# A change to a kernel

A Trainium2 kernel in raw Bass. Each change is traced through the code before it is run; then its result is given, and at the end why.

## The inputs

The reference program's inputs, by name, type and shape:

~~~text
x: float32 [64, 128, 128]
ctx_512: float32 [64, 120, 64]
L0_xattn_Wq: float32 [128, 128]
L0_xattn_Wkv: float32 [256, 64]
L0_xattn_Wo: float32 [128, 128]
L0_ffn_Wr: float32 [8, 128]
L0_ffn_br: float32 [8]
L0_ffn_W1: float32 [8, 512, 128]
L0_ffn_b1: float32 [8, 512]
L0_ffn_W2: float32 [8, 128, 512]
L0_ffn_b2: float32 [8, 128]
L1_xattn_ln1_g: float32 [128]
L1_xattn_ln1_b: float32 [128]
L1_xattn_ln2_g: float32 [128]
L1_xattn_ln2_b: float32 [128]
L1_xattn_a1_wq: float32 [16, 128, 32]
L1_xattn_a1_wk: float32 [16, 128, 32]
L1_xattn_a1_wv: float32 [16, 128, 32]
L1_xattn_a1_li1_w: float32 [512, 128]
L1_xattn_a1_li1_b: float32 [128]
L1_xattn_a1_lnx_g: float32 [128]
L1_xattn_a1_lnx_b: float32 [128]
L1_xattn_a1_lny_g: float32 [128]
L1_xattn_a1_lny_b: float32 [128]
L1_xattn_a1_ln3_g: float32 [128]
L1_xattn_a1_ln3_b: float32 [128]
L1_xattn_a1_li2_w: float32 [128, 512]
L1_xattn_a1_li2_b: float32 [512]
L1_xattn_a1_li3_w: float32 [512, 128]
L1_xattn_a1_li3_b: float32 [128]
L1_xattn_a2_wq: float32 [16, 128, 32]
L1_xattn_a2_wk: float32 [16, 64, 32]
L1_xattn_a2_wv: float32 [16, 64, 32]
L1_xattn_a2_li1_w: float32 [512, 128]
L1_xattn_a2_li1_b: float32 [128]
L1_xattn_a2_lnx_g: float32 [128]
L1_xattn_a2_lnx_b: float32 [128]
L1_xattn_a2_lny_g: float32 [64]
L1_xattn_a2_lny_b: float32 [64]
L1_xattn_a2_ln3_g: float32 [128]
L1_xattn_a2_ln3_b: float32 [128]
L1_xattn_a2_li2_w: float32 [128, 512]
L1_xattn_a2_li2_b: float32 [512]
L1_xattn_a2_li3_w: float32 [512, 128]
L1_xattn_a2_li3_b: float32 [128]
L1_ffn_router_w: float32 [128, 64]
L1_ffn_w1: float32 [64, 128, 128]
L1_ffn_w2: float32 [64, 64, 128]
~~~

## The kernel

This version passes the check below. Parts that the changes do not touch are left out, as marked.

~~~python
import concourse.bass as bass
from concourse import mybir
from contextlib import ExitStack
F32 = mybir.dt.float32
BF16 = mybir.dt.bfloat16
I32 = mybir.dt.int32
U32 = mybir.dt.uint32
ALU = mybir.AluOpType
ACT = mybir.ActivationFunctionType
AX = mybir.AxisListType
P = 128
TOK = 128
CTX = 120
LAT = 64
HEADS = 16
# ... lines 16 to 21 stand in the diff
EPS = 1e-5
def positive(n):
    return not isinstance(n, int) or n > 0
# ... lines 25 to 31 left out
def build_program(nc, t, out, NB=64):
    NTOK = NB * TOK
    TILES0 = NB + E0
# ... lines 35 to 39 left out
    xs_d = nc.dram_tensor("xs_d", (SLOTS0, P), F32).ap()
    y0_d = nc.dram_tensor("y0_d", (NTOK, P), F32).ap()
    list0_d = nc.dram_tensor("list0_d", (SLOTS0, 1), I32).ap()
# ... lines 43 to 46 left out
    with ctx:
        def sb(name, shape, dt=F32):
            return ctx.enter_context(nc.sbuf_tensor(name, shape, dt))
        def sem(name):
            return ctx.enter_context(nc.semaphore(name))
        xres = sb("xres", [P, NB, P])
        ctx_sb = sb("ctx_sb", [CTX, NB, LAT])
        pover = sb("pover", [P, NB, E1])
        big = sb("big", [P, 12288])
# ... lines 56 to 62 left out
        cst_i = sb("cst_i", [P, CSTI_WIDTH], I32)
        ident = cst[:, 0:128]
# ... lines 65 to 69 left out
        tilenum = cst[0:1, 238:238 + TILES0]
        dimcol = cst[:, 318:446].rearrange("p (g m) -> p g m", g=NG)
        kone = cst[:, 446:450]
# ... lines 73 to 85 stand in the diff
        wq, wk, wv, li1, li2, li3 = ([sb(f"{n}{a}", [P, 512]) for a in (1, 2)]
                                     for n in ("wq", "wk", "wv", "li1", "li2", "li3"))
        b2c = [sb(f"b2c{a}", [P, 4]) for a in (1, 2)]
        li1b, li3b, g_ln, b_ln = ([sb(f"{n}{a}", [P, P]) for a in (1, 2)]
                                  for n in ("li1b", "li3b", "g_ln", "b_ln"))
# ... lines 91 to 97 stand in the diff
        pTm = sb("pTm", [P, 2, 512])
        rd = sb("rd", [P, HEADS])
        rdx = sb("rdx", [P, 2 * P])
        rS = sb("rS", [P, 512])
        oT = sb("oT", [P, 2, 512])
# ... lines 103 to 108 left out
        denT = sb("denT", [P, 512])
# ... lines 110 to 112 left out
        shared = sb("shared", [P, 1024])
        xxb = shared[:, 0:512].rearrange("p (u d) -> p u d", d=P)
# ... lines 115 to 121 stand in the diff
        z3T = sb("z3T", [P, P])
        xnS = sb("xnS", [P, 2, P])
        xnT = sb("xnT", [P, P])
        st_h, st_x, st_c, st_3, st_n = (sb(n, [P, 10]) for n in
                                        ("st_h", "st_x", "st_c", "st_3", "st_n"))
        lg = sb("lg", [P, E1])
        v8 = sb("v8", [P, 8])
        i8 = sb("i8", [P, 8], U32)
# ... lines 130 to 138 left out
        mask_b = sb("mask_b", [P, E1], BF16)
        mask_f = sb("mask_f", [P, E1])
        count0 = sb("count0", [P, E0])
        count1 = sb("count1", [P, E1])
        pos = sb("pos", [P, E1])
        posw = sb("posw", [P, E1])
# ... lines 145 to 150 stand in the diff
        RING = 8
        RC = 8
        ids = denT[:, 0:TILES0].bitcast(I32)
# ... lines 154 to 167 left out
        etile_i = sb("etile_i", [1, TILES0], I32)
        base_i = sb("base_i", [1, TILES0], I32)
        filled_i = sb("filled_i", [1, E0], I32)
# ... lines 171 to 177 stand in the diff
        nm_part = [nm.rearrange("p (g k) -> p g k", g=NG)[:, :, 4 * k:4 * k + 4] for k in range(3)]
        nm_up = nm.bitcast(BF16).rearrange("p (k o) -> p k o", o=2)[:, :, 1]
        nm_upper = [nm_up.rearrange("p (g k) -> p g k", g=NG)[:, :, 4 * k:4 * k + 4] for k in range(2)]
# ... lines 181 to 193 left out
        bank += [ctx.enter_context(nc.psum_tensor(f"bank{i}", [P, 512], F32)) for i in range(4, 8)]
        obank, dbank = bank[4], bank[5]
        m0, m1 = bank[6], bank[7]
# ... lines 197 to 201 left out
        s_made = sem("s_made")
        s_init = sem("s_init")
        s_c0 = sem("s_c0")
# ... lines 205 to 211 stand in the diff
        s_scoreT, s_pexp, s_pmask = sem("s_scoreT"), sem("s_pexp"), sem("s_pmask")
        s_den, s_denT = sem("s_den"), sem("s_denT")
        s_val, s_oTb = sem("s_val"), sem("s_oTb")
        s_hvar, s_hrstd = sem("s_hvar"), sem("s_hrstd")
        s_xvar, s_xrstd = sem("s_xvar"), sem("s_xrstd")
        s_csix, s_cvar, s_crstd = sem("s_csix"), sem("s_cvar"), sem("s_crstd")
        s_hadd, s_nadd, s_cadd = sem("s_hadd"), sem("s_nadd"), sem("s_cadd")
# ... lines 219 to 227 left out
        s_li1 = sem("s_li1")
# ... lines 229 to 238 left out
        s_nvar, s_nrstd = sem("s_nvar"), sem("s_nrstd")
        s_xn, s_xnt, s_xnT = sem("s_xn"), sem("s_xnt"), sem("s_xnT")
        s_lgps = sem("s_lgps")
        s_lg = sem("s_lg")
# ... lines 243 to 245 left out
        s_cum = sem("s_cum")
# ... lines 247 to 253 stand in the diff
        s_ids = [sem(f"s_ids{k}") for k in range(RING)]
        s_g = [sem(f"s_g{k}") for k in range(RING)]
        s_gt, s_gT = sem("s_gt"), sem("s_gT")
        s_hps, s_h = sem("s_hps"), sem("s_h")
# ... lines 258 to 263 stand in the diff
        s_sil = sem("s_sil")
# ... lines 265 to 273 left out
        NINIT = -(-(SLOTS0 // P) // P)
        class Work:
# ... lines 276 to 282 left out
            def n(self, each, k=0):
                return self.i * (self.per * each) + ((self.base + self.off) * each + k)
# ... lines 285 to 290 left out
            def pair(self, each):
                return self.i * each + self.first // 2 * each
# ... lines 293 to 322 left out
        def slot_uses(i, k, d):
            return i + (k - d) // RING
        block = ctx.enter_context(nc.Block())
        @block.sync
        def _(sp):
# ... lines 328 to 381 left out
            def half_a(at):
# ... lines 383 to 389 left out
                if u:
                    sp.dma_start(c_rows[u.batch], zeros4).then_inc(s_c0, 16)
# ... lines 392 to 403 left out
            for e in range(E0):
                at = sp.value_load(filled_i[0:1, e:e + 1], min_val=0, max_val=E0 * REGION0)
# ... lines 406 to 413 stand in the diff
                j = i * RING + k
                at = sp.value_load(base_i[0:1, bass.ds(j, 1)], min_val=0, max_val=SLOTS0 - P)
                if positive(n := i * 32):
                    sp.wait_ge(s_ids[k], n)
                    sp.nop(nofuse=True)
                sp.dma_start(ids[:, j:j + 1], list0_d[bass.ds(at, P), :]).then_inc(s_ids[k], 16)
                if positive(n := j + 1 - RING):
                    sp.wait_ge(s_gt, n)
                    sp.nop(nofuse=True)
# ... lines 423 to 429 stand in the diff
                if y and y.a == 0:
                    if positive(n := y.b(1, -1)):
                        sp.wait_ge(s_x2, n)
                        sp.nop(nofuse=True)
                    sp.dma_start(yb[:, y.bs, :], y0_d[bass.ds(y.batch * P, P), :])\
                        .then_inc(s_y0[y.bs], 16)
# ... lines 436 to 441 left out
            for s in range(2):
# ... lines 443 to 449 stand in the diff
                load_rows1(j)
# ... lines 451 to 459 left out
                sp.wait_ge(s_yld[k], 16 * (E1 // RING))
# ... lines 461 to 467 stand in the diff
                    sp.wait_ge(s_cs, n)
                    sp.nop(nofuse=True)
                sp.dma_start(cb[k].rearrange("p (k d) -> p k d", k=TOPK),
                             c_v4[bass.ds((i * RC + k) * P, P), :, :]).then_inc(s_cld[k], 16)
# ... lines 472 to 488 left out
        def _(pe):
            mm, tr = nc.tensor.matmul, nc.tensor.transpose
            def router_logits(v, b, w, n):
                pe.wait_ge(s_xnT, v.gb(1, 1))
                mm(b[:, 0:n], xnT[:, :], w[:, :], start=True, stop=True).then_inc(s_lgps, 1)
            def router_counts(v, b, n):
                pe.wait_ge(s_mask, v.gb(1, 1))
                mm(b[:, 0:n], ltri[:, :], mask_b[:, 0:n], start=True, stop=True)
                mm(b[:, n:2 * n], onesb[:, :], mask_b[:, 0:n], start=True, stop=True)\
                    .then_inc(s_cum, 1)
            pe.wait_ge(s_const, 80)
            pe.wait_ge(s_load0, 16 * 6)
            pe.wait_ge(s_made, 4)
            pe.wait_ge(s_x[0], 32)
            def score_rows_a(u):
# ... lines 504 to 506 left out
                for k in range(2):
                    if positive(n := u.n(2, k - 1)):
                        pe.wait_ge(s_aexp, n)
# ... lines 510 to 516 left out
            def score_columns_a(u):
                s = u.slot
                pe.wait_ge(s_anmT, u.n(1, 1))
                for j in range(4):
                    q = j // 2
                    for g in range(NG):
                        r = slice(32 * g, 32 * g + 32)
                        last = mm(core[0:CTX, g, j * P:(j + 1) * P], kT2[r, s, j * CTX:(j + 1) * CTX],
                                  qT[r, s, q * P:(q + 1) * P], start=True, stop=True)
# ... lines 526 to 545 stand in the diff
                if t3:
                    pe.wait_ge(s_res, t3.n(1, 1))
                if h:
                    pe.wait_ge(s_z, h.n(1, 1))
                    tr(m0[:, 0:P], zS[:, :], ident)
                    tr(m0[0:LAT, P:P + CTX], ctx_sb[:, h.batch, :], ident[0:CTX, 0:CTX]).then_inc(s_ht, 1)
                if u:
# ... lines 553 to 573 stand in the diff
                        pe.wait_ge(s_oT, t2.n(1, 1))
                    tr(obank[:, 0:P], nma[:, 0:P], ident)
                    tr(obank[:, P:2 * P], nma[:, 16:P + 16], ident).then_inc(s_anmt, 1)
                if t2:
# ... lines 578 to 596 stand in the diff
            def tokens_in(u, q):
# ... lines 598 to 604 left out
                tr(bank[q][:, 0:P], xg1[:, k, 0:P] if u.base else xg[:, k, :], ident).then_inc(s_gt, 1)
# ... lines 606 to 646 left out
            def score_rows(u):
                s, T = u.slot, u.T
# ... lines 649 to 665 left out
            def values_b(t):
                s, T = t.slot, t.T
# ... lines 668 to 677 left out
            def score_columns(u):
                s, T = u.slot, u.T
# ... lines 680 to 691 left out
            def half_b(at):
                u, t, t2, t3, t4, t6, h = (at(0), at(-1), at(-2), at(-3), at(-4), at(-6), at(1))
# ... lines 694 to 828 left out
        def _(act):
            af = nc.scalar.activation
            act.wait_ge(s_x[0], 32)
            def half_a(at):
                u, t, t3, h = at(0), at(-1), at(-3), at(1)
                if h:
# ... lines 835 to 849 stand in the diff
                    last.then_inc(s_k, 1)
                if u:
                    act.wait_ge(s_acols, u.n(1, 1))
                    for k in range(2):
                        dst = pTmb[k][0:CTX, :, :] if u.slot else pTb[0:CTX, 2 * k:2 * k + 2, :]
                        af(dst, core[0:CTX, 2 * k:2 * k + 2, :], ACT.Exp).then_inc(s_aexp, 1)
# ... lines 856 to 863 stand in the diff
            pipeline_a(act, half_a)
# ... lines 865 to 898 left out
            def half_b(at):
                u, t2, t4, t5, h = at(0), at(-2), at(-4), at(-5), at(1)
# ... lines 901 to 958 left out
            def last_slot(u, k, q):
                act.wait_ge(s_y, u.count(1, 1))
                af(ylast[96:128, k, :], bank[6 + q][96:128, 0:P], ACT.Copy).then_inc(s_yl, 1)
# ... lines 962 to 977 left out
        def _(pool):
            g_ = nc.gpsimd
            def rstd(st, added, n, rows=P, a=1.0, c=EPS):
                g_.tensor_scalar(st[0:rows, 8:9], st[0:rows, 7:8], a, c, ALU.mult, ALU.add).then_inc(added, 1)
                pool.wait_ge(added, n)
                pool.nop(nofuse=True)
                return g_.tensor_tensor(st[0:rows, 9:10], st[0:rows, 8:9], neghalf[0:rows, :], ALU.pow)
            def normalise(dst, src, st, rows=P):
                return g_.tensor_scalar(dst, src, st[0:rows, 6:7], st[0:rows, 9:10],
                                        ALU.subtract, ALU.mult)
            pool.wait_ge(s_const, 80)
            def half_a(at):
                t2, t5, h2 = at(-2), at(-5), at(2)
                if h2:
# ... lines 992 to 1021 stand in the diff
                pool.nop(nofuse=True)
                g_.indirect_dma_start(out=dst, out_offset=bass.IndirectOffsetOnAxis(
                    ap=at.bitcast(U32), axis=0), in_=src[:, k, :], in_offset=None,
                    bounds_check=dst.shape[0] - 1, oob_is_err=False)\
                    .then_inc(s_ysc[k], 16)
            def context_roots(g):
# ... lines 1028 to 1030 left out
                g_.tensor_scalar(crs[:, b], cstat[:, b, 1], 1.0, EPS, ALU.mult, ALU.add).then_inc(s_cadd, 1)
# ... lines 1032 to 1055 left out
            def scatter_pick(v, k):
                if v and v.a:
# ... lines 1058 to 1060 left out
                    g_.indirect_dma_start(out=xs1_d, out_offset=bass.IndirectOffsetOnAxis(
                        ap=dest[:, v.bs, k:k + 1], axis=0), in_=xpay[:, v.bs, k, :],
                        in_offset=None, bounds_check=SLOTS1 - 1, oob_is_err=False)\
                        .then_inc(s_sc1[v.bs], 16)
            def half_b(at):
                u, t, t2, t3, t6, t7, t8, h2 = (at(0), at(-1), at(-2), at(-3), at(-6), at(-7),
# ... lines 1067 to 1112 left out
                if t:
                    pool.wait_ge(s_3var, t.l(1, 1))
                    pool.nop(nofuse=True)
                    rstd(st_3, s_3add, t.l(1, 1)).then_inc(s_3rstd, 1)
# ... lines 1117 to 1119 left out
            def step_c(i, k):
# ... lines 1121 to 1126 left out
                g_.tensor_tensor(csum2[:, k % 2, 0:256], cb[k][:, 0:256], cb[k][:, 256:512],
                                 ALU.add).then_inc(s_cs, 1)
# ... lines 1129 to 1131 left out
        def _(dve):
            v_ = nc.vector
            def after():
                dve.drain()
            def copy(o, i):
                return v_.tensor_copy(o, i)
            def norm_stats(st, src, done, rows=P):
                v_.bn_stats(st[0:rows, 0:6], src)
                after()
                v_.bn_aggr(st[0:rows, 6:8], st[0:rows, 0:6]).then_inc(done, 1)
            def normalise(dst, src, st, rows=P):
                return v_.tensor_scalar(dst, src, st[0:rows, 6:7], st[0:rows, 9:10],
                                        ALU.subtract, ALU.mult)
            v_.memset(zeros[:, :], 0.0).then_inc(s_made, 1)
            v_.memset(onesb[:, :], 1.0)
# ... lines 1147 to 1185 stand in the diff
                    dve.nop(nofuse=True)
                    last = v_.tensor_reduce(nma[:, 16:P + 16].rearrange("p (g k) -> p g k", g=NG)[:, 2 * k:2 * k + 2, 0:4],
# ... lines 1188 to 1191 left out
            def add_maxima_a(u):
                dve.wait_ge(s_anmt, u.n(1, 1))
# ... lines 1194 to 1245 stand in the diff
            v_.tensor_tensor(nt_f[:, :], count0[0:1, :], cst[0:1, 224:232], ALU.subtract)
            after()
# ... lines 1248 to 1268 left out
            copy(etile_i[:, :], etile[:, :]).then_inc(s_map, 1)
# ... lines 1270 to 1278 left out
            def hidden0(u, q):
# ... lines 1280 to 1282 left out
                v_.tensor_scalar(hidT[u.r % 4][:, 0:P], bank[4 + q][:, 0:P],
                                 w1S[:, u.r % 4, 512:513], 0.0, ALU.add, ALU.max).then_inc(s_h, 1)
# ... lines 1285 to 1289 left out
            def context_six(b):
                v_.bn_stats(six[b % 4][0:CTX, 0:6], ctx_sb[:, b, :]).then_inc(s_csix, 1)
# ... lines 1292 to 1303 left out
            def tile0(i, k, more):
# ... lines 1305 to 1309 left out
                if j < NB:
# ... lines 1311 to 1317 stand in the diff
                    tokens_T(u.shift(2), k % 2)
                if j >= TILES0 - NB:
# ... lines 1320 to 1326 stand in the diff
            ring_rounds(dve, TILES0, tile0, end0)
            def first_rows(h):
                s, b = h.bs, h.batch
                dve.wait_ge(s_y0[s], h.pair(16) + 16)
                v_.tensor_tensor(xres[:, b, :], xres[:, b, :], yb[:, s, :], ALU.add).then_inc(s_x2, 1)
            def first_stats(h):
                if h.a == 0:
                    dve.wait_ge(s_x2, h.b(1, 1))
                    v_.bn_stats(st_h[:, 0:6], xres[:, h.batch, :]).then_inc(s_ln, 1)
                else:
                    v_.bn_stats(st_h[:, 0:6], xp[:, h.bs, :]).then_inc(s_ln, 1)
            def first_mean(h):
                dve.wait_ge(s_ln, h.l(4, 1))
                v_.bn_aggr(st_h[:, 6:8], st_h[:, 0:6]).then_inc(s_hvar, 1)
            def centre(h):
                src = xp[:, h.bs, :] if h.a else xres[:, h.batch, :]
                dve.wait_ge(s_hvar, h.n(1, 1))
                v_.scalar_tensor_tensor(tmp[:, :], src, st_h[:, 6:7], g_ln[h.a][:, :],
                                        ALU.subtract, ALU.mult).then_inc(s_ln, 1)
            def second_rows(h):
# ... lines 1347 to 1350 left out
                v_.scalar_tensor_tensor(xx[:, :], tmp[:, :], st_h[:, 9:10], b_ln[h.a][:, :],
                                        ALU.mult, ALU.add).then_inc(s_ln, 1)
            def second_stats(h):
                dve.wait_ge(s_ln, h.l(4, 3))
                v_.bn_stats(st_x[:, 0:6], xx[:, :]).then_inc(s_ln, 1)
            def second_mean(h):
                dve.wait_ge(s_ln, h.l(4, 4))
                v_.bn_aggr(st_x[:, 6:8], st_x[:, 0:6]).then_inc(s_xvar, 1)
# ... lines 1359 to 1421 left out
            def row_maxima(u):
                T = u.T
# ... lines 1424 to 1432 left out
            def half_b(at):
                u, t, t2, t3, t4, t5, t6 = (at(0), at(-1), at(-2), at(-3), at(-4), at(-5), at(-6))
                h2 = at(2)
                t4, t5, t6 = (v if v and v.a else None for v in (t4, t5, t6))
# ... lines 1437 to 1506 left out
                if t3 and t3.a:
                    dve.wait_ge(s_nrstd, t3.gb(1, 1))
                    if positive(n := t3.b(1, -1)):
                        dve.wait_ge(s_xpay, n)
                    v_.scalar_tensor_tensor(xnS[:, t3.bs, :], xres[:, t3.batch, :], st_n[:, 6:7],
                                            st_n[:, 9:10].to_broadcast([P, P]),
                                            ALU.subtract, ALU.mult).then_inc(s_xn, 1)
                if t:
                    dve.wait_ge(s_li1, t.n(1, 1))
# ... lines 1516 to 1523 left out
                    v_.bn_aggr(st_3[:, 6:8], st_3[:, 0:6]).then_inc(s_3var, 1)
            pipeline_b(dve, half_b)
            def gate(u, q):
# ... lines 1527 to 1529 left out
                v_.tensor_tensor(glu[:, q, q * I1:(q + 1) * I1], bank[2 + q][:, I1:2 * I1], silu[:, q, 0:I1],
                                 ALU.mult).then_inc(s_h, 1)
            def over_T(j):
                dve.wait_ge(s_pot, j + 1)
                copy(pover[:, 2 * j:2 * j + 2, :].rearrange("p b e -> p (b e)"), bank[1][:, P:2 * P])\
                    .then_inc(s_poT, 1)
# ... lines 1536 to 1542 stand in the diff
            def tile1(i, k, more):
                u = Unit(TILES0, i, RING, k)
# ... lines 1545 to 1559 left out
            def step_c(i, k):
# ... lines 1561 to 1563 left out
                v_.tensor_tensor(acc[:, k, :],
                                 xres[:, bass.ds(i * RC + k, 1), :].rearrange("p o d -> p (o d)"),
                                 bank[2 + q][:, 0:P], ALU.add).then_inc(s_acc, 1)
# ... lines 1567 to 1571 left out
                v_.tensor_tensor(outS[:, k, :], acc[:, k, :], acc2[:, k, :], ALU.add)\
                    .then_inc(s_fin, 1)
# ... lines 1574 to 1580 stand in the diff
    p = np.arange(P)
    c[:, 0:128] = np.eye(P)
# ... lines 1583 to 1595 left out
        c[:, 962 + k] = (p // 16) % 2 == k
# ... lines 1597 to 1606 stand in the diff
    o = {"x": a["x"], "ctx": a["ctx_512"]}
    NB = a["x"].shape[0]
    o["cst"], o["cst_i"] = constants(np, NB)
# ... lines 1610 to 1616 stand in the diff
    o["w2T0"] = c(a["L0_ffn_W2"].reshape(E0, P, 4, P).transpose(3, 0, 2, 1))
    o["b10"] = c(a["L0_ffn_b1"].reshape(E0, 4, P).transpose(2, 0, 1))
# ... lines 1619 to 1639 left out
def kernel(**inputs):
# ... lines 1641 to 1645 left out
    NB = a["x"].shape[0]
# ... lines 1647 to 1653 left out
~~~

## The check

Each version is built for the chip and then run in the instruction-level simulator with its race detector on. The run must end, and the outputs must be finite and agree with the reference within bounds. A version can fail by a data race, a semaphore race, a deadlock, NaN or inf, wrong values, a read of memory that it has not written, or a refusal by the build. The simulator fills memory that was never written with NaN and refuses most reads of bytes that still belong to an earlier tile. The race detector takes semaphore waits and drains, with what follows from them, as order. Queue order serves between TensorE's matmuls and transposes, except in the row-tile case below; on another engine it does not order a compute instruction's write after an earlier compute instruction's read, whatever the distance. It also counts as data races, when nothing orders them, two engines on one PSUM bank and 32-partition quadrant, reads included; two matmuls from different row tiles of one tiling mode into one bank and quadrant; and two Pool instructions in which different Q7 cores both read or both write the same 16 partitions, the cores being counted from each operand's start partition. A wait on an engine's compute instruction covers its earlier compute instructions. Most reads of SBUF or PSUM bytes last written under another tensor's name are refused, padding included.

## Change 1, to the kernel above

~~~diff
--- before.py
+++ after.py
@@ -16,6 +16,7 @@
 NG = 4
 D0 = 8
 D1 = 32
+VSLOT, VGROUP = 544, 144
 E0, FF0 = 8, 512
 E1, TOPK, CAP, I1 = 64, 4, 128, 64
 SCALE = float(D1) ** -0.5
@@ -73,13 +74,13 @@
         qmask = cst[:, 450:452]
         padlist0 = cst_i[:, 0:128]
         padlist1 = cst_i[:, 128:256]
-        tokid = cst_i[:, 256:258]
+        tokid = cst_i[:, 256:264]
         ltri = sb("ltri", [P, P], BF16)
         onesb = sb("onesb", [P, P], BF16)
         zeros = sb("zeros", [P, P])
         wqT0 = sb("wqT0", [P, P])
         wkvT0 = sb("wkvT0", [LAT, 2 * P])
-        woT0 = sb("woT0", [P, P])
+        woT0 = big[:, 10752:10752 + 2 * P]
         wrT0 = sb("wrT0", [P, E0])
         br0 = sb("br0", [P, E0])
         rw1 = sb("rw1", [P, E1])
@@ -91,7 +92,7 @@
         cols = sb("cols", [P, 2, 6])
         qT = sb("qT", [P, 2, 512])
         kbd = sb("kbd", [P, NG, 512])
-        v_all = sb("vS", [P, 1024 + 32])
+        v_all = sb("vS", [P, VSLOT + 4 * VGROUP])
         vS = v_all[:, 0:1024].rearrange("p (a w) -> p a w", a=2)
         prob = sb("prob", [P, 2, 512])
         pT = sb("pT", [P, 2, 512])
@@ -115,7 +116,7 @@
         hT = shared[:, 512:1024]
         xo = sb("xo", [P, P])
         ss = sb("ss", [P, 2, P])
-        ssa = woT0
+        ssa = sb("ssa", [P, P])
         ssb = zeros
         xp = sb("xp", [P, 2, P])
         z3 = sb("z3", [P, P])
@@ -145,6 +146,7 @@
         over = sb("over", [P, E1])
         dest_f = sb("dest_f", [P, 4])
         dest = sb("dest", [P, 2, 4], U32)
+        dest0 = sb("dest0", [P, 8], U32)
         xpay = sb("xpay", [P, 2, TOPK, P + 2])
         pay = xpay[:, :, :, P:P + 2]
         pay_i = xpay[:, :, :, :].bitcast(I32)[:, :, :, P:P + 2]
@@ -171,7 +173,7 @@
         kT2 = pTm
         pTb = kbd
         pTmb = (prob, pT)
-        xnR = big[:, 11776:11776 + 4 * P].rearrange("p (u d) -> p u d", d=P)
+        xnR = big[:, 11008:11008 + 8 * P].rearrange("p (u d) -> p u d", d=P)
         nm = rdx[:, 0:P]
         nma = rdx[:, 0:P + 16]
         nmT = rdx[:, P:2 * P]
@@ -205,7 +207,8 @@
         s_q, s_k, s_v = sem("s_q"), sem("s_k"), sem("s_v")
         s_ascore, s_anm, s_anmt, s_anmT = sem("s_ascore"), sem("s_anm"), sem("s_anmt"), sem("s_anmT")
         s_acols, s_aexp = sem("s_acols"), sem("s_aexp")
-        s_aden, s_adenT, s_aval = sem("s_aden"), sem("s_adenT"), sem("s_aval")
+        s_aval, s_arec = sem("s_aval"), sem("s_arec")
+        s_hst, s_nst, s_apick, s_apos = sem("s_hst"), sem("s_nst"), sem("s_apick"), sem("s_apos")
         s_oT = sem("s_oT")
         s_res = sem("s_res")
         s_score, s_nm, s_nmt, s_nmT = sem("s_score"), sem("s_nm"), sem("s_nmt"), sem("s_nmT")
@@ -247,7 +250,6 @@
         s_pos = sem("s_pos")
         s_cumr = sem("s_cumr")
         s_dest = sem("s_dest")
-        s_sc = [sem("s_sc_even"), sem("s_sc_odd")]
         s_sc1 = [sem("s_sc1_even"), sem("s_sc1_odd")]
         s_map, s_filled, s_pad = sem("s_map"), sem("s_filled"), sem("s_pad")
         s_wS = sem("s_wS")
@@ -258,6 +260,7 @@
         s_htr, s_hT = sem("s_htr"), sem("s_hT")
         s_yps, s_y = sem("s_yps"), sem("s_y")
         s_ysc = [sem(f"s_ysc{k}") for k in range(RING)]
+        s_sc, SC = s_ysc, 32 * (NB // RING)
         s_w1 = sem("s_w1")
         s_xpay = sem("s_xpay")
         s_init1 = sem("s_init1")
@@ -406,8 +409,8 @@
                 n = 9 if e == E0 - 1 else 1
                 sp.dma_start(xs_d[bass.ds(at, n * P), :].rearrange("(p a) d -> p a d", a=n),
                              zeros[:, :].unsqueeze(1).to_broadcast([P, n, P])).then_inc(s_pad, 16)
-            for s in range(2):
-                sp.wait_ge(s_sc[s], 32 * (NB // 2))
+            for s in range(8):
+                sp.wait_ge(s_sc[s], SC)
             sp.wait_ge(s_map, 1)
             sp.wait_ge(s_pad, 16 * E0)
             def tile_ids(i, k, more):
@@ -423,7 +426,7 @@
                 sp.dma_start(xg[:, k, :], xs_d[bass.ds(at, P), :]).then_inc(s_ids[k], 16)
             ring_rounds(sp, TILES0, tile_ids, lambda last: None)
             for k in range(RING):
-                sp.wait_ge(s_ysc[k], 16 * (TILES0 // RING))
+                sp.wait_ge(s_ysc[k], SC + 16 * (TILES0 // RING))
             sp.wait_ge(s_y, TILES0)
             def half_b(at):
                 y, t3 = at(4), at(-3)
@@ -443,7 +446,7 @@
                 sp.wait_ge(s_sc1[s], 64 * (NB // 2))
             def load_rows1(j):
                 if positive(n := j // RING):
-                    sp.wait_ge(s_ysc[j % RING], 16 * (TILES0 // RING + n))
+                    sp.wait_ge(s_ysc[j % RING], SC + 16 * (TILES0 // RING + n))
                     sp.nop(nofuse=True)
                 sp.dma_start(xg1[:, j % RING, :], xs1_v[:, j, :]).then_inc(s_g[j % RING], 16)
             for j in range(RING):
@@ -461,7 +464,7 @@
             for q in range(2):
                 sp.dma_start(y127[E1 * q:E1 * q + E1, :], y127_d).then_inc(s_y127d, 16)
             for k in range(RING):
-                sp.wait_ge(s_ysc[k], 16 * ((TILES0 + E1) // RING))
+                sp.wait_ge(s_ysc[k], SC + 16 * ((TILES0 + E1) // RING))
             c_v4 = c_d.rearrange("(t k) d -> t k d", k=TOPK)
             def load_c(i, k):
                 if positive(n := (i * RC + k) - RC + 1):
@@ -526,20 +529,14 @@
                 last.then_inc(s_acols, 1)
             def weights_a(t, g):
                 return pTmb[g // 2][0:CTX, g % 2, :] if t.slot else pTb[0:CTX, g, :]
-            def denominators_a(t):
-                pe.wait_ge(s_aexp, t.n(2, 2))
-                for g in range(NG):
-                    for j in range(4):
-                        last = mm(dbank[32 * j:32 * j + 32, 0:P], dimcol[0:CTX, g, :],
-                                  weights_a(t, g)[:, j * P:(j + 1) * P], start=(g == 0), stop=(g == 3))
-                last.then_inc(s_aden, 1)
             def values_a(t):
                 pe.wait_ge(s_v, t.n(1, 1))
                 for g in range(NG):
                     for j in range(4):
-                        last = mm(obank[32 * j:32 * j + 32, 0:P],
-                                  vS[0:CTX, t.slot, (4 * g + j) * 32:(4 * g + j + 1) * 32],
-                                  weights_a(t, g)[:, j * P:(j + 1) * P], start=(g == 0), stop=(g == 3))
+                        at_v = VSLOT * t.slot + VGROUP * g - 16 * (g % 2) + 32 * j
+                        last = mm(obank[32 * j:32 * j + 32, g // 2 * P:g // 2 * P + P],
+                                  v_all[0:CTX, at_v:at_v + 32],
+                                  weights_a(t, g)[:, j * P:(j + 1) * P], start=(g % 2 == 0), stop=(g % 2 == 1))
                 last.then_inc(s_aval, 1)
             def half_a(at):
                 u, t, t2, t3, t4, t5, h = (at(0), at(-1), at(-2), at(-3), at(-4), at(-5), at(1))
@@ -553,21 +550,22 @@
                     score_rows_a(u)
                 if h:
                     pe.wait_ge(s_zT, h.n(1, 1))
+                if t3:
+                    pe.wait_ge(s_xn, t3.n(1, 1))
+                    tr(m0[:, 256:384], xnR[:, t3.batch % 8, :], ident).then_inc(s_xnt, 1)
+                if h:
                     if u:
                         pe.wait_ge(s_v, u.n(1, 1))
                     mm(m1[:, 0:P], wqT0[:, :], zT[:, :], start=True, stop=True)
                     mm(m1[:, P:P + CTX], wkvT0[:, 0:P], cT[:, :], start=True, stop=True)
                     mm(m1[0:CTX, 256:384], cT[:, :], wkvT0[:, P:2 * P], start=True, stop=True)\
                         .then_inc(s_qps, 1)
-                if t3:
-                    pe.wait_ge(s_xn, t3.n(1, 1))
-                    tr(m0[:, 256:384], xnR[:, t3.batch % 4, :], ident).then_inc(s_xnt, 1)
                 if t4:
                     pe.wait_ge(s_lg, t4.n(1, 1))
                 if t5:
                     pe.wait_ge(s_cumr, t5.n(1, 1))
-                if t:
-                    denominators_a(t)
+                if t3:
+                    router_logits(t3, dbank, wrT0, E0)
                 if u:
                     pe.wait_ge(s_anm, u.n(1, 1))
                     if t2:
@@ -578,19 +576,15 @@
                     pe.wait_ge(s_oT, t2.n(1, 1))
                     if t3:
                         pe.wait_ge(s_xnT, t3.n(1, 1))
-                    mm(m0[:, 0:P], oT[:, t2.slot, 0:P], woT0[:, :], start=True, stop=True)\
+                    mm(m0[:, 0:P], oT[:, t2.slot, 0:P], woT0[:, 0:P], start=True, stop=False)
+                    mm(m0[:, 0:P], oT[:, t2.slot, P:2 * P], woT0[:, P:2 * P], start=False, stop=True)\
                         .then_inc(s_li1, 1)
+                if t4:
+                    router_counts(t4, dbank[:, P:2 * P], E0)
                 if u:
                     score_columns_a(u)
                 if t:
                     values_a(t)
-                if t and (t3 or t4):
-                    pe.wait_ge(s_adenT, t.n(1, 1))
-                if t3:
-                    pe.wait_ge(s_xnT, t3.n(1, 1))
-                    router_logits(t3, dbank, wrT0, E0)
-                if t4:
-                    router_counts(t4, dbank[:, P:2 * P], E0)
             pipeline_a(pe, half_a, before_loop=lambda: pe.wait_ge(s_x[1], 32))
             pe.wait_ge(s_map, 1)
             pe.wait_ge(s_ffnw, 288)
@@ -835,15 +829,15 @@
                     act.wait_ge(s_ht, h.n(1, 1))
                     af(cT[:, :], m0[0:LAT, P:P + CTX], ACT.Copy)
                     af(zT[:, :], m0[:, 0:P], ACT.Copy).then_inc(s_zT, 1)
+                if t3:
+                    act.wait_ge(s_xnt, t3.n(1, 1))
+                    af(xnT[:, :], m0[:, 256:384], ACT.Copy).then_inc(s_xnT, 1)
+                if h:
                     act.wait_ge(s_qps, h.n(1, 1))
                     for q in range(2):
                         last = af(qT[:, h.slot, q * P:(q + 1) * P], m1[:, 0:P], ACT.Identity,
                                   bias=zeros[:, 0:1], scale=qmask[:, q:q + 1])
                     last.then_inc(s_q, 1)
-                if t3:
-                    act.wait_ge(s_xnt, t3.n(1, 1))
-                    af(xnT[:, :], m0[:, 256:384], ACT.Copy).then_inc(s_xnT, 1)
-                if h:
                     for j in range(4):
                         last = af(kT2[:, h.slot, j * CTX:(j + 1) * CTX], m1[:, P:P + CTX], ACT.Identity,
                                   bias=kone[:, j:j + 1], scale=kmask[:, j:j + 1])
@@ -856,8 +850,8 @@
                 if h:
                     if t:
                         act.wait_ge(s_aval, t.n(1, 1))
-                    at_v = 512 * h.slot
-                    af(v_all[0:CTX, at_v:at_v + 544].rearrange("p (g w) -> p g w", g=NG)[:, :, 0:P]
+                    at_v = VSLOT * h.slot
+                    af(v_all[0:CTX, at_v:at_v + 4 * VGROUP].rearrange("p (g w) -> p g w", g=NG)[:, :, 0:P]
                        .rearrange("p g (j c) -> p g j c", j=4)[:, :, :, 0:D0],
                        m1[0:CTX, 256:384].rearrange("p (g j d) -> p g j d", g=NG, j=4), ACT.Copy)\
                         .then_inc(s_v, 1)
@@ -992,30 +986,31 @@
                     pool.wait_ge(s_hvar, h2.n(1, 1))
                     pool.nop(nofuse=True)
                     rstd(st_h, s_hadd, h2.n(1, 1)).then_inc(s_hrstd, 1)
-                if t5:
-                    if t5.off == 0 and isinstance(t5.i, int):
-                        pool.wait_ge(s_init, 16 * NINIT)
-                    pool.wait_ge(s_dest, t5.n(1, 1))
-                    pool.nop(nofuse=True)
-                    g_.indirect_dma_start(out=list0_d, out_offset=bass.IndirectOffsetOnAxis(
-                        ap=dest[:, t5.bs, 0:1], axis=0), in_=tokid[:, t5.bs:t5.bs + 1],
-                        in_offset=None).then_inc(s_sc[t5.bs], 16)
-                    g_.indirect_dma_start(out=xs_d, out_offset=bass.IndirectOffsetOnAxis(
-                        ap=dest[:, t5.bs, 0:1], axis=0), in_=xnR[:, t5.batch % 4, :],
-                        in_offset=None).then_inc(s_sc[t5.bs], 16)
                 if t2:
                     pool.wait_ge(s_nvar, t2.n(1, 1))
                     pool.nop(nofuse=True)
                     rstd(st_n, s_nadd, t2.n(1, 1)).then_inc(s_nrstd, 1)
                     pool.wait_ge(s_nrstd, t2.n(1, 1))
                     pool.nop(nofuse=True)
-                    if positive(n := t2.pair(32) - 32):
-                        pool.wait_ge(s_sc[t2.bs], n)
+                    if positive(n := t2.batch // 8 * 32):
+                        pool.wait_ge(s_sc[t2.batch % 8], n)
                         pool.nop(nofuse=True)
                     if positive(n := t2.n(1, -1)):
                         pool.wait_ge(s_xnt, n)
                         pool.nop(nofuse=True)
-                    normalise(xnR[:, t2.batch % 4, :], xres[:, t2.batch, :], st_n).then_inc(s_xn, 1)
+                    normalise(xnR[:, t2.batch % 8, :], xres[:, t2.batch, :], st_n).then_inc(s_xn, 1)
+                if t5:
+                    if t5.off == 0 and isinstance(t5.i, int):
+                        pool.wait_ge(s_init, 16 * NINIT)
+                    pool.wait_ge(s_dest, t5.n(1, 1))
+                    pool.nop(nofuse=True)
+                    s = t5.batch % 8
+                    g_.indirect_dma_start(out=list0_d, out_offset=bass.IndirectOffsetOnAxis(
+                        ap=dest0[:, s:s + 1], axis=0), in_=tokid[:, s:s + 1],
+                        in_offset=None).then_inc(s_sc[s], 16)
+                    g_.indirect_dma_start(out=xs_d, out_offset=bass.IndirectOffsetOnAxis(
+                        ap=dest0[:, s:s + 1], axis=0), in_=xnR[:, s, :],
+                        in_offset=None).then_inc(s_sc[s], 16)
             pipeline_a(pool, half_a)
             def scatter(u, k, dst, at, src):
                 pool.wait_ge(s_y, u.count(1, 1))
@@ -1147,39 +1142,49 @@
             v_.memset(count1[:, :], 0.0)
             v_.memset(nma, 0.0)
             v_.memset(v_all[:, :], 0.0).then_inc(s_made, 1)
+            dve.wait_ge(s_made, 2)
+            for s in range(2):
+                v_.memset(v_all[:, VSLOT * s:VSLOT * s + 4 * VGROUP].rearrange("p (g w) -> p g w", g=NG)[:, :, 0:P]
+                          .rearrange("p g (j c) -> p g j c", j=4)[:, :, :, D0:D0 + 1], 1.0)
             dve.wait_ge(s_const, 80)
             copy(count0[:, :], slot0)
             copy(pickb[:, :, :], rS[:, :].rearrange("p (c t) -> p c t", c=4))
             copy(identb[:, :], ident)
             copy(ltri[:, :], xx[:, :]).then_inc(s_made, 1)
             for s in range(2):
-                copy(pay_i[:, s, :, 0], cst_i[:, 258 + 4 * s:262 + 4 * s])
+                copy(pay_i[:, s, :, 0], cst_i[:, 264 + 4 * s:268 + 4 * s])
             dve.wait_ge(s_load0, 16 * 6)
             v_.tensor_scalar(wqT0[:, :], wqT0[:, :], float(D0) ** -0.5, None, ALU.mult)\
                 .then_inc(s_made, 1)
             dve.wait_ge(s_x[0], 32)
-            def choose_a(v):
+            def top_a(v):
                 dve.wait_ge(s_lg, v.n(1, 1))
                 dve.nop(nofuse=True)
-                v_.max(out=v8[:, :], in_=lg[:, 0:E0])
-                after()
-                v_.max_index(i8[:, :], v8[:, :], lg[:, 0:E0])
-                after()
+                v_.max(out=v8[:, :], in_=lg[:, 0:E0]).then_inc(s_apick, 1)
+            def index_a(v):
+                dve.wait_ge(s_apick, v.n(2, 1))
+                dve.nop(nofuse=True)
+                v_.max_index(i8[:, :], v8[:, :], lg[:, 0:E0]).then_inc(s_apick, 1)
+            def mask_a(v):
+                dve.wait_ge(s_apick, v.n(2, 2))
                 v_.tensor_tensor(mask_b[:, 0:E0], iota64[:, 0:E0], i8[:, 0:1].to_broadcast([P, E0]),
                                  ALU.is_equal).then_inc(s_mask, 1)
-            def dest_a(v):
-                s = v.bs
-                dve.wait_ge(s_cum, v.n(1, 1))
-                v_.tensor_tensor(pos[:, 0:E0], dbank[:, P:P + E0], count0[:, :], ALU.add)
-                after()
+            def positions_a(v):
+                v_.tensor_tensor(pos[:, 0:E0], dbank[:, P:P + E0], count0[:, :], ALU.add).then_inc(s_apos, 1)
+            def counts_a(v):
+                dve.wait_ge(s_apos, v.n(2, 1))
                 v_.tensor_tensor(count0[:, :], dbank[:, P + E0:P + 2 * E0], count0[:, :], ALU.add)\
                     .then_inc(s_cumr, 1)
-                v_.tensor_tensor(posw[:, 0:E0], pos[:, 0:E0], mask_b[:, 0:E0], ALU.mult)
-                if positive(n := v.pair(32)):
+            def weighted_a(v):
+                v_.tensor_tensor(posw[:, 0:E0], pos[:, 0:E0], mask_b[:, 0:E0], ALU.mult).then_inc(s_apos, 1)
+            def tokens_a(v):
+                s = v.batch % 8
+                if positive(n := v.batch // 8 * 32):
                     dve.wait_ge(s_sc[s], n)
-                v_.tensor_scalar(tokid[:, s:s + 1], tokid[:, s:s + 1], 2.0 * P, None, ALU.add)
-                after()
-                v_.tensor_reduce(dest[:, s, 0:1], posw[:, 0:E0], AX.X, ALU.max).then_inc(s_dest, 1)
+                v_.tensor_scalar(tokid[:, s:s + 1], tokid[:, s:s + 1], 8.0 * P, None, ALU.add)
+            def dest_a(v):
+                dve.wait_ge(s_apos, v.n(2, 2))
+                v_.tensor_reduce(dest0[:, v.batch % 8:v.batch % 8 + 1], posw[:, 0:E0], AX.X, ALU.max).then_inc(s_dest, 1)
             def maxima_a(u):
                 for k in range(2):
                     dve.wait_ge(s_ascore, u.n(2, k + 1))
@@ -1194,52 +1199,78 @@
                 dve.wait_ge(s_q, u.n(1, 1))
                 v_.tensor_tensor(qT[:, u.slot, 0:2 * P], qT[:, u.slot, 0:2 * P], obank[:, 0:2 * P], ALU.add)\
                     .then_inc(s_anmT, 1)
+            def denominators_a(t):
+                dve.wait_ge(s_aval, t.n(1, 1))
+                v_.transpose(out=denT[:, 0:2 * P], in_=obank[:, 0:2 * P]).then_inc(s_arec, 1)
             def reciprocals_a(t):
-                dve.wait_ge(s_aden, t.n(1, 1))
-                v_.transpose(out=denT[:, 0:P], in_=dbank[:, 0:P]).then_inc(s_adenT, 1)
-                after()
-                v_.reciprocal(rd[:, :].rearrange("p (b g) -> p b g", b=4),
-                              denT[:, 0:P].rearrange("p (b g x) -> p b g x", b=4, g=NG)[:, :, :, 0])
-                after()
-                v_.transpose(out=rS[:, 0:P].rearrange("p (h x) -> p h x", x=D0),
-                             in_=rd[:, :].unsqueeze(2).to_broadcast([P, HEADS, D0]))
+                dve.wait_ge(s_arec, t.n(3, 1))
+                v_.reciprocal(rd[:, :], denT[:, 0:2 * P].rearrange("p (m x) -> p m x", x=2 * D0)[:, :, D0])\
+                    .then_inc(s_arec, 1)
+            def spread_a(t):
+                dve.wait_ge(s_arec, t.n(3, 2))
+                v_.transpose(out=rS[:, 0:2 * P].rearrange("p (h x) -> p h x", x=2 * D0),
+                             in_=rd[:, :].unsqueeze(2).to_broadcast([P, HEADS, 2 * D0])).then_inc(s_arec, 1)
+            def attended_a(t):
+                dve.wait_ge(s_arec, t.n(3, 3))
+                v_.tensor_tensor(oT[:, t.slot, 0:2 * P], obank[:, 0:2 * P], rS[:, 0:2 * P], ALU.mult)\
+                    .then_inc(s_oT, 1)
             def half_a(at):
                 u, t, t2, t3, t4, h2 = at(0), at(-1), at(-2), at(-3), at(-4), at(2)
                 if u:
                     maxima_a(u)
                 if h2:
-                    norm_stats(st_h, xres[:, h2.batch, :], s_hvar)
+                    v_.bn_stats(st_h[:, 0:6], xres[:, h2.batch, :]).then_inc(s_hst, 1)
                 if u:
                     add_maxima_a(u)
-                if t:
-                    reciprocals_a(t)
+                if h2:
+                    dve.wait_ge(s_hst, h2.n(1, 1))
+                    v_.bn_aggr(st_h[:, 6:8], st_h[:, 0:6]).then_inc(s_hvar, 1)
+                if t2:
+                    dve.wait_ge(s_li1, t2.n(1, 1))
+                    v_.tensor_tensor(xres[:, t2.batch, :], xres[:, t2.batch, :], m0[:, 0:P], ALU.add)\
+                        .then_inc(s_res, 1)
+                if t4:
+                    dve.wait_ge(s_cum, t4.n(1, 1))
+                if t3:
+                    dve.wait_ge(s_lgps, t3.n(1, 1))
+                    v_.tensor_tensor(lg[:, 0:E0], dbank[:, 0:E0], br0[:, :], ALU.add).then_inc(s_lg, 1)
+                if t4:
+                    positions_a(t4)
+                if t2:
+                    if t3:
+                        dve.wait_ge(s_xn, t3.n(1, 1))
+                    dve.wait_ge(s_res, t2.n(1, 1))
+                    v_.bn_stats(st_n[:, 0:6], xres[:, t2.batch, :]).then_inc(s_nst, 1)
+                if t4:
+                    counts_a(t4)
+                if t3:
+                    top_a(t3)
+                if t4:
+                    weighted_a(t4)
+                if t2:
+                    dve.wait_ge(s_nst, t2.n(1, 1))
+                    v_.bn_aggr(st_n[:, 6:8], st_n[:, 0:6]).then_inc(s_nvar, 1)
+                if t3:
+                    index_a(t3)
                 if h2:
                     dve.wait_ge(s_hrstd, h2.n(1, 1))
                     if positive(n := h2.n(1, 0)):
                         dve.wait_ge(s_ht, n)
                     normalise(zS[:, :], xres[:, h2.batch, :], st_h).then_inc(s_z, 1)
+                if t:
+                    denominators_a(t)
+                if t3:
+                    mask_a(t3)
+                if t:
+                    reciprocals_a(t)
                 if t4:
-                    choose_a(t4)
-                if t2:
-                    dve.wait_ge(s_li1, t2.n(1, 1))
-                    v_.tensor_tensor(xres[:, t2.batch, :], xres[:, t2.batch, :], m0[:, 0:P], ALU.add)\
-                        .then_inc(s_res, 1)
-                    if t3:
-                        dve.wait_ge(s_xn, t3.n(1, 1))
-                    after()
-                    norm_stats(st_n, xres[:, t2.batch, :], s_nvar)
+                    tokens_a(t4)
                 if t:
-                    after()
-                    dve.wait_ge(s_aval, t.n(1, 1))
-                    v_.tensor_tensor(oT[:, t.slot, 0:P], obank[:, 0:P], rS[:, 0:P], ALU.mult)\
-                        .then_inc(s_oT, 1)
-                if t3:
-                    dve.wait_ge(s_lgps, t3.n(1, 1))
-                    if t4:
-                        dve.wait_ge(s_cum, t4.n(1, 1))
-                    v_.tensor_tensor(lg[:, 0:E0], dbank[:, 0:E0], br0[:, :], ALU.add).then_inc(s_lg, 1)
+                    spread_a(t)
                 if t4:
                     dest_a(t4)
+                if t:
+                    attended_a(t)
             pipeline_a(dve, half_a, before_loop=lambda: dve.wait_ge(s_x[1], 32))
             after()
             copy(filled_i[:, :], count0[0:1, :]).then_inc(s_filled, 1)
@@ -1311,7 +1342,7 @@
                     context_stats(j)
                 if earlier(i, k, 2):
                     if positive(n := slot_uses(i, k, 2) * 16):
-                        dve.wait_ge(s_ysc[(k - 2) % RING], n)
+                        dve.wait_ge(s_ysc[(k - 2) % RING], SC + n)
                         dve.nop(nofuse=True)
                     result0(u.shift(-2), (k - 2) % RING)
                 if j + 2 < TILES0:
@@ -1320,7 +1351,7 @@
                     context_rows(j - TILES0 + NB)
             def end0(last):
                 for k in (RING - 2, RING - 1):
-                    dve.wait_ge(s_ysc[k], last * 16)
+                    dve.wait_ge(s_ysc[k], SC + last * 16)
                     result0(Unit(0, last, RING, k), k)
             for k in range(2):
                 tokens_T(Unit(0, 0, RING, k), k)
@@ -1536,7 +1567,7 @@
             def result1(i, k, d):
                 u, k = Unit(TILES0, i, RING, k - d), (k - d) % RING
                 dve.wait_ge(s_yps, u.count(1, 1))
-                dve.wait_ge(s_ysc[k], slot_uses(i, u.r, 0) * 16 + 16 * (TILES0 // RING))
+                dve.wait_ge(s_ysc[k], SC + slot_uses(i, u.r, 0) * 16 + 16 * (TILES0 // RING))
                 dve.nop(nofuse=True)
                 v_.tensor_scalar(yS1[:, k, :], bank[6 + k % 2][:, 0:P], xg1[:, k, P + 1:P + 2], None,
                                  ALU.mult).then_inc(s_y, 1)
@@ -1574,7 +1605,7 @@
             for j in range(NB):
                 step_c(j // RC, j % RC)
 CST_WIDTH = 238 + 80 + 512 + 128 + 6
-CSTI_WIDTH = 256 + 2 + 8
+CSTI_WIDTH = 256 + 8 + 8
 def constants(np, NB):
     ntok = NB * TOK
     c = np.zeros((P, CST_WIDTH), np.float32)
@@ -1597,10 +1628,11 @@
     n = np.zeros((P, CSTI_WIDTH), np.int32)
     n[:, 0:128] = ntok + np.arange(P)
     n[:, 128:256:2] = (TOPK * ntok + p)[:, None]
+    for s in range(8):
+        n[:, 256 + s] = p + TOK * s - 8 * TOK
     for s in range(2):
-        n[:, 256 + s] = p + TOK * s - 2 * TOK
         for k in range(TOPK):
-            n[:, 258 + 4 * s + k] = (p + TOK * s - 2 * TOK) * TOPK + k
+            n[:, 264 + 4 * s + k] = (p + TOK * s - 2 * TOK) * TOPK + k
     return c, n
 def layouts(np, a):
     c = np.ascontiguousarray
@@ -1610,7 +1642,9 @@
     o["ltri"] = np.triu(np.ones((P, P), np.float32), 1)
     o["wqT0"] = c(a["L0_xattn_Wq"].T)
     o["wkvT0"] = c(a["L0_xattn_Wkv"].T)
-    o["woT0"] = c(a["L0_xattn_Wo"].T.reshape(4, 4, D0, P).transpose(1, 0, 2, 3).reshape(P, P))
+    wo = np.zeros((4, 2, 2 * D0, 2, P), np.float32)
+    wo[:, :, 0:D0] = a["L0_xattn_Wo"].T.reshape(2, 2, 4, D0, P).transpose(2, 1, 3, 0, 4)
+    o["woT0"] = wo.reshape(P, 2 * P)
     o["wrT0"] = c(a["L0_ffn_Wr"].T)
     o["br0"] = a["L0_ffn_br"]
     o["w1T0"] = c(a["L0_ffn_W1"].transpose(2, 0, 1))
~~~

### Trace

1. The hunks in order.
- Constants: `VSLOT, VGROUP = 544, 144`.
- Buffers: `tokid` 8 columns; `woT0` in `big[10752:11008]`; `v_all` 1056 to 1120 columns; own `ssa`; new `dest0`; `xnR` 8 slots at `big[11008:12032]`.
- Semaphores: `s_aden`, `s_adenT` and two `s_sc` go; five come; `s_sc` becomes `s_ysc`, offset `SC`.
- SP: waits gain `SC`.
- PE: `denominators_a` removed, `values_a` writes `obank[:, 0:256]`, two `woT0` matmuls into `m0`, router matmuls moved.
- ACT: `xnT` copy before `qT`; new v stride.
- Pool: scatter after normalise, slot `batch % 8`.
- DVE: ones columns, drains replaced by self-waits, denominators taken from `obank`.
- Host: `cst_i` columns, padded `woT0`.

2. v layout. ACT writes 544·slot + 144g + 32j + 0..7, and the memset puts ones at +8. PE reads from 544·slot + 144g − 16(g%2) + 32j, width 32. Slot 0, g=1, j=3 reads 224..255 with data at 240..247 and the one at 248, so rows 16..24 of the tile. Slot 0, g=3, j=3 reads 512..543 with data at 528..535. Slot 1 starts at 544 and ends at 1119, inside 1120. Slots do not overlap.

3. Who writes the padding? `memset(v_all)` raises `s_made` to 2, DVE waits for 2, then writes the ones. The `ltri` and `wqT0` increments make 3 and 4, and PE waits for 4, so both memsets are covered. In phase a ACT never writes column 8.

4. Accumulation in `obank`. Per quadrant j the order is g=0 start, g=1 stop on columns 0:128, then g=2 start, g=3 stop on 128:256. The second start clears the quadrant's bits over the whole bank, as the Trainium skill's PSUM page says, but only bits; the first group is finished. Data survives.

5. Denominator algebra. After the 32×32 transpose, column 32b+r holds row r. Viewed as 16m+x with x=8, m=2b gives r=8 and m=2b+1 gives r=24, the ones rows. Spreading `rd` over 16 columns and transposing gives row r, block b the value of m=2b+r//16. Rows 9..15 and 25..31 are 0 times a finite number. `wo` has axes (j, g%2, 16, g//2, out), and head 4g+j reshapes as (g//2, g%2, j, d), transposed (2,1,3,0,4). It matches `oT[:, slot, P*(g//2)]`, and row 8 meets a zero weight.

6. `denominators_a` held `pe.wait_ge(s_aexp, t.n(2, 2))`, now gone. Do the exps of t precede `values_a(t)`? `score_rows_a(u)` waits `u.n(2, k-1)`; for u=1, k=1 that is 2, which is t=0's pair. For u=40 it is 80, again the pair of t=39. In the drain step u is absent with t=63. There `router_logits(t3)` waits `s_xnT` for batch 61, whose ACT copy is issued after the exps of 63 in the previous step. A wait on an ACT instruction covers its earlier ones, and this wait stands before `values_a`. Closed, though narrowly.

7. `obank` reuse. The `nma` transposes follow the `s_oT` wait of t2; `values_a(t)` follows `s_anmT` through `score_columns_a(u)`. Without u, the `s_oT` wait of t2 stands. All DVE reads of `obank` for t end at `attended_a`, which raises `s_oT`.

8. `dbank`. PE writes logits of t3 after `s_lg` of t4 and `s_cumr` of t5, then counts of t4. DVE could read logits while PE writes counts into that bank? DVE has `dve.wait_ge(s_cum, t4.n(1, 1))` before the `lg` add, so no. The mask of t4 was made a step earlier. The next logits wait for both `s_lg` and `s_cumr`.

9. `m0`. The `xnR` transpose now follows `s_zT` and the `s_res` wait. ACT reads columns 256:384, and the `woT0` pair waits `s_xnT`, so DVE's residual read comes after ACT's. Nothing sits between the start and stop matmuls.

10. DVE hazards without drains.
- `mask_a(t3)` overwrites `mask_b` after `weighted_a(t4)` read it: the wait on `s_apick` 2b+2 covers `index_a`, issued after `weighted_a`.
- `posw`: `counts_a` waits on a `positions_a` issued after the former `dest_a`.
- `count0`: `s_apos` 2b+1 covers the read.
- `i8`, `v8`, `lg`: covered by the `s_apick` waits.
- `rd`, `rS`, `denT`: `s_arec` 3t+1..3 chain them.
- `st_h[6:8]`: `s_hst` covers the previous normalise, issued before `bn_stats`.
- `st_n`: the `s_xn` wait of t3 precedes `bn_stats`.

11. Slots of 8. Batch 8 waits `s_sc[0] >= 32`, that is the two scatters of batch 0, issued in step 5; `normalise` of 8 is in step 10. Batch 63 waits 224 on slot 7, with 7 earlier pairs. No further increment can be in flight, since the next belongs to the batch itself. `tokens_a` has the same wait before `tokid` and `dest0` are rewritten. Batch 8 gets p + 1024. `s_dest` comes after both writes. `xnR` reaches the scatter through `s_xn`, `s_xnt`, `s_xnT`, `s_lgps` and on to `s_dest`.

12. Totals. `SC` is 32·8 = 256 and SP waits for it on all 8 before any tile load, so no tile scatter can add to it. All printed `s_ysc` waits carry `SC`. Left-out lines with such waits cannot be checked.

13. Is `s_sc[t2.batch % 8]` a legal Python index? It needs an integer batch. The body of `Work` and `pipeline_a` is left out. DVE's `tile0` compares `j < NB`, so loops there are unrolled; for phase a this stays unseen.

14. Cycles within a step: PE needs `s_z`, `s_xn`, `s_lg`, `s_cumr`, `s_oT`, `s_mask` from the previous step. DVE's order (`s_anm`, `s_anmT`, then `s_li1`, `s_cum`, `s_lgps`, `s_aval`) follows PE's order. ACT takes `s_ht`, `s_xnt`, `s_qps`, `s_acols`, `s_aval` as PE issues them. Pool takes `s_hvar`, `s_nvar`, with `s_xnt` issued early by PE, then `s_dest` of the previous step. No cycle.

15. Space and overlap. SBUF grows by 256 + 32 + 24 = 312 bytes per partition; the total cannot be formed. `xnR` ends at 12032 of 12288. Whether other views of `big` meet 10752:11776 during phase a stands in left-out lines. Net one more semaphore. `cst_i` is 272 wide, and the `pay` columns end at 272.

16. Weighing. No printed line yields a fault. The riskiest access is `values_a` of batch 63 on the ACT exps without its own wait, closed by `pe.wait_ge(s_xnT, v.gb(1, 1))` in `router_logits`. What remains is the unseen use of `big` and the type of `batch`. The forecast is a pass.

Verdict before the run: it passes the check (chance of passing: 80 in 100).

### Result

The version passed the check. It also gave the right result on a Trainium2 chip.

## Why change 1 passed

A near version failed with a semaphore race:

~~~text
SemaphoreRace: DVE (I-46198) waits for semaphore $194 s_sc_even >= 32, which can be met by Pool (I-36513) (incremented it to 16), Pool (I-36516) (incremented it to 32) and also by Pool (I-36563) (incremented it to 48), Pool (I-36566) (incremented it to 64): on hardware the wait may pass after either.
~~~

From that version to this one (the hunks that bear on the fault; 10 others are left out):

~~~diff
--- before.py
+++ after.py
@@ -147,5 +147,5 @@
         dest_f = sb("dest_f", [P, 4])
         dest = sb("dest", [P, 2, 4], U32)
-        dest0 = sb("dest0", [P, 4], U32)
+        dest0 = sb("dest0", [P, 8], U32)
         xpay = sb("xpay", [P, 2, TOPK, P + 2])
         pay = xpay[:, :, :, P:P + 2]
@@ -251,5 +251,4 @@
         s_cumr = sem("s_cumr")
         s_dest = sem("s_dest")
-        s_sc = [sem("s_sc_even"), sem("s_sc_odd")]
         s_sc1 = [sem("s_sc1_even"), sem("s_sc1_odd")]
         s_map, s_filled, s_pad = sem("s_map"), sem("s_filled"), sem("s_pad")
@@ -262,4 +261,5 @@
         s_yps, s_y = sem("s_yps"), sem("s_y")
         s_ysc = [sem(f"s_ysc{k}") for k in range(RING)]
+        s_sc, SC = s_ysc, 32 * (NB // RING)
         s_w1 = sem("s_w1")
         s_xpay = sem("s_xpay")
@@ -410,6 +410,6 @@
                 sp.dma_start(xs_d[bass.ds(at, n * P), :].rearrange("(p a) d -> p a d", a=n),
                              zeros[:, :].unsqueeze(1).to_broadcast([P, n, P])).then_inc(s_pad, 16)
-            for s in range(2):
-                sp.wait_ge(s_sc[s], 32 * (NB // 2))
+            for s in range(8):
+                sp.wait_ge(s_sc[s], SC)
             sp.wait_ge(s_map, 1)
             sp.wait_ge(s_pad, 16 * E0)
@@ -993,6 +993,6 @@
                     pool.wait_ge(s_nrstd, t2.n(1, 1))
                     pool.nop(nofuse=True)
-                    if positive(n := t2.pair(32) - 96):
-                        pool.wait_ge(s_sc[t2.bs], n)
+                    if positive(n := t2.batch // 8 * 32):
+                        pool.wait_ge(s_sc[t2.batch % 8], n)
                         pool.nop(nofuse=True)
                     if positive(n := t2.n(1, -1)):
@@ -1005,10 +1005,11 @@
                     pool.wait_ge(s_dest, t5.n(1, 1))
                     pool.nop(nofuse=True)
+                    s = t5.batch % 8
                     g_.indirect_dma_start(out=list0_d, out_offset=bass.IndirectOffsetOnAxis(
-                        ap=dest0[:, t5.batch % 4:t5.batch % 4 + 1], axis=0), in_=tokid[:, t5.batch % 4:t5.batch % 4 + 1],
-                        in_offset=None).then_inc(s_sc[t5.bs], 16)
+                        ap=dest0[:, s:s + 1], axis=0), in_=tokid[:, s:s + 1],
+                        in_offset=None).then_inc(s_sc[s], 16)
                     g_.indirect_dma_start(out=xs_d, out_offset=bass.IndirectOffsetOnAxis(
-                        ap=dest0[:, t5.batch % 4:t5.batch % 4 + 1], axis=0), in_=xnR[:, t5.batch % 8, :],
-                        in_offset=None).then_inc(s_sc[t5.bs], 16)
+                        ap=dest0[:, s:s + 1], axis=0), in_=xnR[:, s, :],
+                        in_offset=None).then_inc(s_sc[s], 16)
             pipeline_a(pool, half_a)
             def scatter(u, k, dst, at, src):
@@ -1178,11 +1179,11 @@
                 v_.tensor_tensor(posw[:, 0:E0], pos[:, 0:E0], mask_b[:, 0:E0], ALU.mult).then_inc(s_apos, 1)
             def tokens_a(v):
-                s = v.batch % 4
-                if positive(n := v.pair(32) - 32):
-                    dve.wait_ge(s_sc[v.bs], n)
-                v_.tensor_scalar(tokid[:, s:s + 1], tokid[:, s:s + 1], 4.0 * P, None, ALU.add)
+                s = v.batch % 8
+                if positive(n := v.batch // 8 * 32):
+                    dve.wait_ge(s_sc[s], n)
+                v_.tensor_scalar(tokid[:, s:s + 1], tokid[:, s:s + 1], 8.0 * P, None, ALU.add)
             def dest_a(v):
                 dve.wait_ge(s_apos, v.n(2, 2))
-                v_.tensor_reduce(dest0[:, v.batch % 4:v.batch % 4 + 1], posw[:, 0:E0], AX.X, ALU.max).then_inc(s_dest, 1)
+                v_.tensor_reduce(dest0[:, v.batch % 8:v.batch % 8 + 1], posw[:, 0:E0], AX.X, ALU.max).then_inc(s_dest, 1)
             def maxima_a(u):
                 for k in range(2):
~~~

The easiest place to break is the count that guards reuse of `tokid`, `dest0` and `xnR`, because each batch's two scatters complete asynchronously. The near version had four slots of `tokid` and `dest0` but two semaphores by parity. Its `tokens_a` waited for `v.pair(32) - 32`. For batch 4 that is 64 - 32 = 32, meant as batch 0's two scatters. Batch 2's scatters, issued on Pool a step earlier, raise the same `s_sc_even`. The message shows this: `>= 32` can be met by increments to 16 and 32, and also by those to 48 and 64 (likely batches 0 and 2).

The rule is the message's, and the Trainium skill's DMA page gives the hardware reason: two DMAs in flight on one semaphore can fill each other's count, so the page advises one semaphore per in-flight slot.

Here `s = v.batch % 8` picks slot and semaphore together. `if positive(n := v.batch // 8 * 32):` asks for every increment issued so far: batch 8 waits 32 on slot 0, batch 63 waits 224 on slot 7. The next increment needs this batch's own `s_dest`. Pool's `t2.batch // 8 * 32` does the same for `xnR`.

The later reuse as `s_ysc` is safe because SP waits `SC` = 256 on all eight before the first tile load. The starting kernel had two slots of `tokid` and `dest` and waited the full `v.pair(32)`; its four slots of `xnR` waited `t2.pair(32) - 32`, which was every increment issued by then on that semaphore.

The trace in hindsight. The forecast was right. Step 11 decided it: each wait equals all increments issued on that slot, 32 for batch 8 and 224 for batch 63, and the next belongs to the batch itself. Step 12 adds the hand-over at 256.

Step 14 is false where it says the DVE order "follows PE's order": PE issues the `s_lgps` matmul before the `s_li1` and `s_cum` ones, while DVE waits `s_li1`, `s_cum`, `s_lgps`. No cycle follows, as none of these PE instructions waits on a later DVE one of the same step.

Steps 12, 13 and 15 left doubts on unseen lines: further `s_ysc` waits, whether `batch` is a Python integer, and other views of `big`. The pass settles them for this program.

To carry over. When a change deepens the slots behind asynchronous DMAs, check that the semaphores deepen with them: a wait for less than every increment issued on a shared semaphore can be met by a later slot's DMA, unless that DMA is ordered after the wait or after the increments that the wait counts.
